# A change to a kernel

A Trainium2 kernel in Tile for eight cores. Each change is traced through the code before it is run; then its result is given, and at the end why.

## The reference

~~~python
import numpy as np
import jax
import jax.numpy as jnp
def _softmax(x, axis=-1):
    return jax.nn.softmax(x, axis=axis)
def _gelu(x):
    return jax.nn.gelu(x, approximate=True)
def _silu(x):
    return jax.nn.silu(x)
def _sigmoid(x):
    return jax.nn.sigmoid(x)
def _layernorm(x, axis=-1, eps=1e-05):
    m = jnp.mean(x, axis=axis, keepdims=True)
    v = jnp.var(x, axis=axis, keepdims=True)
    return (x - m) / jnp.sqrt(v + eps)
def _scatter_add(tgt, idx, src, axis=0):
    return tgt.at[idx].add(src)
def _segment_sum(src, seg, n):
    return jax.ops.segment_sum(src, seg, n)
kernel_name = 'mk_prb_d1_jaxref_r8_5c19c8'
def setup_float32(seed: int=0):
    np.random.seed(seed)
    _w = jnp.asarray
    def _L0_attn_setup():
        import jax, jax.numpy as jnp
        import numpy as np
        D_MODEL = 256
        N_HEADS = 16
        HEAD_DIM = D_MODEL // N_HEADS
        B, T = (2, 256)
        key = jax.random.key(0)
        ks = jax.random.split(key, 9)
        s = 0.02
        x = jax.random.normal(ks[0], (B, T, D_MODEL), dtype=jnp.float32)
        Wq = jax.random.normal(ks[1], (N_HEADS, D_MODEL, HEAD_DIM), dtype=jnp.float32) * s
        bq = jax.random.normal(ks[2], (N_HEADS, HEAD_DIM), dtype=jnp.float32) * s
        Wk = jax.random.normal(ks[3], (N_HEADS, D_MODEL, HEAD_DIM), dtype=jnp.float32) * s
        bk = jax.random.normal(ks[4], (N_HEADS, HEAD_DIM), dtype=jnp.float32) * s
        Wv = jax.random.normal(ks[5], (N_HEADS, D_MODEL, HEAD_DIM), dtype=jnp.float32) * s
        bv = jax.random.normal(ks[6], (N_HEADS, HEAD_DIM), dtype=jnp.float32) * s
        Wo = jax.random.normal(ks[7], (D_MODEL, D_MODEL), dtype=jnp.float32) * s
        bo = jax.random.normal(ks[8], (D_MODEL,), dtype=jnp.float32) * s
        return {'x': x, 'Wq': Wq, 'bq': bq, 'Wk': Wk, 'bk': bk, 'Wv': Wv, 'bv': bv, 'Wo': Wo, 'bo': bo}
    _L0_attn_in = _L0_attn_setup()
    def _L0_ffn_setup():
        import jax, jax.numpy as jnp
        import numpy as np
        NUM_EXPERTS = 8
        TOP_K = 2
        HIDDEN = 256
        INTER = 256
        SWIGLU_LIMIT = 7.0
        BATCH, SEQ = (4, 256)
        key = jax.random.key(0)
        k0, k1, k2, k3, k4 = jax.random.split(key, 5)
        x = jax.random.normal(k0, (BATCH, SEQ, HIDDEN), jnp.float32)
        Wr = jax.random.normal(k1, (HIDDEN, NUM_EXPERTS), jnp.float32) * 0.02
        Wg = jax.random.normal(k2, (NUM_EXPERTS, HIDDEN, INTER), jnp.float32) * 0.02
        Wu = jax.random.normal(k3, (NUM_EXPERTS, HIDDEN, INTER), jnp.float32) * 0.02
        Wd = jax.random.normal(k4, (NUM_EXPERTS, INTER, HIDDEN), jnp.float32) * 0.02
        return {'hidden_states': x, 'Wr': Wr, 'Wg': Wg, 'Wu': Wu, 'Wd': Wd}
    _L0_ffn_in = _L0_ffn_setup()
    _d = {'L0_attn_x': _L0_attn_in['x'], 'L0_attn_Wq': _L0_attn_in['Wq'], 'L0_attn_bq': _L0_attn_in['bq'], 'L0_attn_Wk': _L0_attn_in['Wk'], 'L0_attn_bk': _L0_attn_in['bk'], 'L0_attn_Wv': _L0_attn_in['Wv'], 'L0_attn_bv': _L0_attn_in['bv'], 'L0_attn_Wo': _L0_attn_in['Wo'], 'L0_attn_bo': _L0_attn_in['bo'], 'L0_ffn_Wr': _L0_ffn_in['Wr'], 'L0_ffn_Wg': _L0_ffn_in['Wg'], 'L0_ffn_Wu': _L0_ffn_in['Wu'], 'L0_ffn_Wd': _L0_ffn_in['Wd']}
    _x0 = _d['L0_attn_x']
    _d['L0_attn_x'] = jax.random.normal(jax.random.fold_in(jax.random.key(0), 1), (2, 1024, 256), dtype=_x0.dtype)
    del _x0
    return _d
def reference_float32(L0_attn_x, L0_attn_Wq, L0_attn_bq, L0_attn_Wk, L0_attn_bk, L0_attn_Wv, L0_attn_bv, L0_attn_Wo, L0_attn_bo, L0_ffn_Wr, L0_ffn_Wg, L0_ffn_Wu, L0_ffn_Wd):
    def _L0_attn_ref(x, Wq, bq, Wk, bk, Wv, bv, Wo, bo):
        import jax, jax.numpy as jnp
        import numpy as np
        D_MODEL = 256
        N_HEADS = 16
        HEAD_DIM = D_MODEL // N_HEADS
        B, T = (2, 256)
        Bn, Tn, C = x.shape
        H, _, D = Wq.shape
        scale = D ** (-0.5)
        q = jnp.einsum('btc,hcd->bhtd', x, Wq) + bq[None, :, None, :]
        k = jnp.einsum('btc,hcd->bhtd', x, Wk) + bk[None, :, None, :]
        v = jnp.einsum('btc,hcd->bhtd', x, Wv) + bv[None, :, None, :]
        scores = jnp.einsum('bhtd,bhsd->bhts', q, k) * scale
        neg = jnp.finfo(scores.dtype).min
        causal = jnp.triu(jnp.full((Tn, Tn), neg, dtype=scores.dtype), k=1)
        probs = jax.nn.softmax(scores + causal, axis=-1)
        y = jnp.einsum('bhts,bhsd->bhtd', probs, v)
        y = y.transpose(0, 2, 1, 3).reshape(Bn, Tn, H * D)
        return y @ Wo + bo
    def _L0_ffn_ref(hidden_states, Wr, Wg, Wu, Wd):
        import jax, jax.numpy as jnp
        import numpy as np
        NUM_EXPERTS = 8
        TOP_K = 2
        HIDDEN = 256
        INTER = 256
        SWIGLU_LIMIT = 7.0
        BATCH, SEQ = (4, 256)
        router_logits = jnp.einsum('bsh,he->bse', hidden_states, Wr)
        topk_logits, selected = jax.lax.top_k(router_logits, TOP_K)
        router_probs = jax.nn.softmax(topk_logits, axis=-1)
        out = jnp.zeros_like(hidden_states)
        for e in range(NUM_EXPERTS):
            w_e = jnp.where(selected == e, router_probs, 0.0).sum(axis=-1, keepdims=True)
            g = jnp.einsum('bsh,hi->bsi', hidden_states, Wg[e])
            g = jnp.clip(jax.nn.silu(g), -SWIGLU_LIMIT, SWIGLU_LIMIT)
            u = jnp.einsum('bsh,hi->bsi', hidden_states, Wu[e])
            h = jnp.einsum('bsi,ih->bsh', g * u, Wd[e])
            out = out + h * w_e
        return out
    x = L0_attn_x
    xn = _layernorm(x, axis=-1)
    x = x + _L0_attn_ref(xn, L0_attn_Wq, L0_attn_bq, L0_attn_Wk, L0_attn_bk, L0_attn_Wv, L0_attn_bv, L0_attn_Wo, L0_attn_bo) + _L0_ffn_ref(xn, L0_ffn_Wr, L0_ffn_Wg, L0_ffn_Wu, L0_ffn_Wd)
    return x
_drawn_inputs = setup_float32
def setup_float32(seed=0):
    import zlib
    import numpy as np
    out = dict(_drawn_inputs(seed))
    spreads = {}
    factors = {'L0_attn_Wq': 8.0,
     'L0_attn_bq': 8.0,
     'L0_attn_Wk': 8.0,
     'L0_attn_bk': 64.0,
     'L0_attn_Wv': 6.421,
     'L0_attn_bv': 8.0,
     'L0_attn_Wo': 5.035,
     'L0_attn_bo': 9.348,
     'L0_ffn_Wr': 5.46,
     'L0_ffn_Wg': 4.738,
     'L0_ffn_Wu': 4.684,
     'L0_ffn_Wd': 4.687}
    for name, (base, spread) in spreads.items():
        noise = np.random.default_rng([zlib.crc32(name.encode()), seed]).standard_normal(out[name].shape)
        drawn = base * np.exp(spread * noise) if base else spread * noise
        out[name] = jnp.asarray(drawn.astype(out[name].dtype))
    for name, factor in factors.items():
        out[name] = (out[name] * factor).astype(out[name].dtype)
    return out
def setup_inputs():
    return {k: jnp.asarray(v).astype(jnp.bfloat16) for k, v in setup_float32(0).items()}
def reference(**inputs):
    out = reference_float32(**{k: v.astype(jnp.float32) for k, v in inputs.items()})
    return jax.tree.map(lambda v: v.astype(jnp.bfloat16), out)
~~~

## The kernel

This version passes the check below.

~~~python
import concourse.bass as bass
import concourse.tile as tile
from concourse import mybir
from concourse.libnrt import PhysicalAddress, get_dma_mask_from_physical, logical_to_physical_core_id
F32, BF16, U32 = mybir.dt.float32, mybir.dt.bfloat16, mybir.dt.uint32
AF, ALU, AX = mybir.ActivationFunctionType, mybir.AluOpType, mybir.AxisListType
POOL = mybir.EngineType.Pool
ORDERED = {POOL, mybir.EngineType.PE, mybir.EngineType.Activation, mybir.EngineType.DVE, mybir.EngineType.SP}
SHIFT = 26.0
AHEAD = 3
EPS = 1e-5
def input_shard_spec():
    grp = ("core_b", "hbm")
    return {
        "L0_attn_x": ("core_a", grp, None),
        "L0_attn_Wq": (grp, None, None),
        "L0_attn_bq": (grp, None),
        "L0_attn_Wk": (grp, None, None),
        "L0_attn_bk": (grp, None),
        "L0_attn_Wv": (grp, None, None),
        "L0_attn_bv": (grp, None),
    }
def bcast(ap, pos, n):
    a = list(ap.ap)
    a.insert(pos, [0, n])
    return bass.AP(tensor=ap.tensor, offset=ap.offset, ap=a)
def peers(arm):
    base = arm.logical - arm.logical % 8
    out = []
    for r in range(8):
        phys = logical_to_physical_core_id(base + r, arm.node_id_4, trn_type="TRN2")
        out.append((PhysicalAddress.from_phys(phys, node_id=arm.node_id_4), phys))
    return arm.logical % 8, out
def split_engines(mask, taken, n):
    mine = [e for e in range(16) if (mask & ~taken) >> e & 1][:n]
    assert len(mine) == n
    return sum(1 << e for e in mine)
def kernel(tc: tile.TileContext, ins: dict, outs: list) -> None:
    nc = tc.nc
    out = outs[0]
    x = ins["L0_attn_x"]
    with (
        tc.tile_pool(name="const", bufs=1) as cp,
        tc.tile_pool(name="work", bufs=2) as wp,
        tc.tile_pool(name="pt", bufs=6) as ptp,
        tc.tile_pool(name="hbm", bufs=1, space=bass.MemoryType.DRAM) as hp,
        tc.tile_pool(name="ps_s", bufs=3, space=bass.MemoryType.PSUM) as ps_s,
        tc.tile_pool(name="ps_a", bufs=1, space=bass.MemoryType.PSUM) as ps_a,
        tc.tile_pool(name="ps_m", bufs=3, space=bass.MemoryType.PSUM) as ps_m,
        tc.tile_pool(name="ps_o", bufs=1, space=bass.MemoryType.PSUM) as ps_o,
    ):
        xT = [cp.tile([128, 4, 2, 128], BF16, name=f"xT{c}") for c in range(2)]
        y_rx = [cp.tile([128, 256], BF16, name=f"y_rx{c}") for c in range(2)]
        out_rx = cp.tile([128, 8, 2, 256], BF16, name="out_rx")
        nc.gpsimd.memset(out_rx[:, 0:4].bitcast(U32), 0)
        nc.vector.memset(out_rx[:, 4:8].bitcast(U32), 0)
        with (
            tc.collective(
                replica_groups=[list(range(8))],
                shared_outs=[xT[0][:], xT[1][:], y_rx[0][:], y_rx[1][:], out_rx[:]],
                sems=6,
            ) as cc,
            tc.manual_schedule(engines=ORDERED),
        ):
            w_hbm = hp.tile([8, 256], BF16, name="w_hbm")
            body(tc, nc, cc, ins, out, w_hbm, cp, wp, ptp, ps_s, ps_a, ps_m, ps_o, xT, y_rx, out_rx)
def body(tc, nc, cc, ins, out, w_hbm, cp, wp, ptp, ps_s, ps_a, ps_m, ps_o, xT, y_rx, out_rx):
    s_x, s_y, s_o = cc.sems[0:2], cc.sems[2:4], cc.sems[4:6]
    x_sb = cp.tile([128, 2, 256], BF16, name="x_sb")
    nc.sync.dma_start(out=x_sb[:, 0, :], in_=ins["L0_attn_x"][0, 0:128, :])
    nc.scalar.dma_start(out=x_sb[:, 1, :], in_=ins["L0_attn_x"][0, 128:256, :])
    scr = cp.tile([128, 2], F32, name="scr")
    nc.vector.memset(scr[:], 1.0)
    nc.scalar.activation(out=scr[:, 0:1], in_=scr[:, 1:2], func=AF.Sqrt)
    wq = cp.tile([128, 2, 4, 32], BF16, name="wq")
    wk = cp.tile([128, 2, 4, 32], BF16, name="wk")
    wv = cp.tile([128, 2, 4, 16], BF16, name="wv")
    brow = cp.tile([1, 2, 4, 32], BF16, name="brow")
    ident = cp.tile([128, 128], BF16, name="ident")
    ones = cp.tile([128, 128], BF16, name="ones")
    qz = [cp.tile([128, 4, 512], BF16, name=f"qz{c}") for c in range(2)]
    nc.gpsimd.memset(wk[:].bitcast(U32), 0)
    nc.gpsimd.memset(wq[:].bitcast(U32), 0)
    nc.vector.memset(ones[:], 1.0)
    nc.gpsimd.affine_select(out=ident[:], in_=ones[:], pattern=[[1, 128]], compare_op=ALU.is_equal, fill=0.0, base=0, channel_multiplier=-1)
    nc.vector.memset(brow[:].bitcast(U32), 0)
    nc.vector.memset(brow[:, 0, :, 16:17], 1.0)
    nc.vector.memset(brow[:, 1, :, 16:17], -4.0 * SHIFT)
    for c in range(2):
        nc.gpsimd.memset(qz[c][:].bitcast(U32), 0)
    vaug = cp.tile([128, 8, 4, 17], BF16, name="vaug")
    nc.vector.memset(vaug[:, :, :, 16:17], 1.0)
    iota8 = cp.tile([128, 8], F32, name="iota8")
    for e in range(8):
        nc.vector.memset(iota8[:, e:e + 1], float(e))
    eps = cp.tile([128, 1], F32, name="eps")
    nc.vector.memset(eps[:], EPS)
    wg, wu, wd = [], [], []
    wo = cp.tile([128, 2, 256], BF16, name="wo")
    bo = cp.tile([128, 256], BF16, name="bo")
    bv = cp.tile([128, 64], BF16, name="bv")
    wr = cp.tile([128, 2, 8], BF16, name="wr")
    def load_pair(lst, nm, e, gate=None):
        w = cp.tile([128, 4, 256], BF16, name=f"{nm}{e}")
        if gate is not None:
            nc.gpsimd.tensor_copy(w[0:1, 0, 0:1], gate)
        nc.sync.dma_start(out=w[:], in_=ins[f"L0_ffn_{nm}"][e:e + 2, :, :].rearrange("e (k p) n -> p (e k) n", p=128))
        lst.extend([w[:, 0:2, :], w[:, 2:4, :]])
    load_pair(wg, "Wg", 0)
    load_pair(wu, "Wu", 0)
    nc.sync.dma_start(out=wr[:], in_=ins["L0_ffn_Wr"][:, :].rearrange("(k p) e -> p k e", p=128))
    for k in range(2):
        nc.sync.dma_start(out=wk[:, k, :, 0:16], in_=ins["L0_attn_Wk"][:, k * 128:(k + 1) * 128, :].rearrange("h p d -> p h d"))
    for k in range(2):
        nc.sync.dma_start(out=wq[:, k, :, 0:16], in_=ins["L0_attn_Wq"][:, k * 128:(k + 1) * 128, :].rearrange("h p d -> p h d"))
    nc.sync.dma_start(out=brow[:, 0, :, 0:16], in_=ins["L0_attn_bq"][:, :].rearrange("(one h) d -> one h d", one=1))
    nc.sync.dma_start(out=brow[:, 1, :, 0:16], in_=ins["L0_attn_bk"][:, :].rearrange("(one h) d -> one h d", one=1))
    for k in range(2):
        nc.sync.dma_start(out=wv[:, k, :, :], in_=ins["L0_attn_Wv"][:, k * 128:(k + 1) * 128, :].rearrange("h p d -> p h d"))
    nc.sync.dma_start(out=bv[:], in_=bcast(ins["L0_attn_bv"][:, :].rearrange("h d -> (h d)"), 0, 128))
    stats = cp.tile([128, 2, 6], F32, name="stats")
    mv = cp.tile([128, 2, 2], F32, name="mv")
    rstd = cp.tile([128, 2], F32, name="rstd")
    nmean = cp.tile([128, 2], F32, name="nmean")
    xn = cp.tile([128, 2, 256], BF16, name="xn")
    xmine = cp.tile([128, 2, 2, 128], BF16, name="xmine")
    xr = cp.tile([128, 2, 2, 128], BF16, name="xr")
    def send_x(c):
        for arm in tc.SwitchCoreId([POOL], n=256):
            r, pa = peers(arm)
            me = pa[r][1]
            tr, taken = [], 0
            for g in range(4):
                to, phys = pa[r - r % 4 + g]
                m = split_engines(get_dma_mask_from_physical(me, phys), taken, 4)
                taken |= m
                tr.append(bass.RemoteDMATransfer(dma_engine_mask=m, srcs=[xmine[:, c]], dsts=[bass.Dst(xT[c][:, r % 4, :, :], rid=to.rid, pnc=to.pnc, write_sem=s_x[c].sem)]))
            cc.remote_dma_fused(tr)
    def norm_stats(t):
        nc.vector.bn_stats(stats[:, t, :], x_sb[:, t, :])
        nc.vector.bn_aggr(mv[:, t, :], stats[:, t, :])
        nc.scalar.activation(out=rstd[:, t:t + 1], in_=mv[:, t, 1:2], func=AF.Sqrt, bias=eps[:])
    def norm_apply(t):
        nc.vector.reciprocal(rstd[:, t:t + 1], rstd[:, t:t + 1])
        nc.vector.tensor_scalar(out=xn[:, t, :], in0=x_sb[:, t, :], scalar1=mv[:, t, 0:1], scalar2=rstd[:, t:t + 1], op0=ALU.subtract, op1=ALU.mult)
    def turn(dst, src, t, copy):
        p = ps_m.tile([128, 2, 128], BF16, tag="m")
        for k in range(2):
            nc.tensor.transpose(p[:, k, :], src[:, t, k * 128:(k + 1) * 128], ident[:])
        copy(dst[:, t], p[:])
    wb = cp.tile([128, 8, 256], BF16, name="wb")
    webT = cp.tile([8, 256], BF16, name="webT")
    def make_wb():
        p = ps_m.tile([8, 256], BF16, tag="m")
        for c in range(2):
            nc.tensor.transpose(p[:, c * 128:(c + 1) * 128], web[:, c, :], ident[:])
        nc.vector.tensor_copy(webT[:], p[:])
    def load_wb():
        nc.sync.dma_start(out=w_hbm[:], in_=webT[:])
        load_pair(wd, "Wd", 2)
        for j in range(2):
            nc.sync.dma_start(out=wb[:, 4 * j:4 * j + 4, :], in_=bcast(w_hbm[4 * j:4 * j + 4, :], 0, 128))
    kT = cp.tile([128, 4, 2, 128], BF16, name="kT")
    qT = [cp.tile([128, 512], BF16, name=f"qT{c}") for c in range(2)]
    def do_k(c):
        p = ps_m.tile([128, 512], F32, tag="m")
        for k in range(2):
            nc.tensor.matmul(p[:], lhsT=wk[:, k, :, :], rhs=xT[c][:, :, k, :], start=(k == 0), stop=(k == 1))
        nc.scalar.activation(out=kT[:, :, c, :], in_=p[:].rearrange("p (g t) -> p g t", g=4), func=AF.Identity, bias=bqf[:, 1:2])
    def do_q(c):
        p = ps_m.tile([128, 512], F32, tag="m")
        for k in range(2):
            nc.tensor.matmul(p[:], lhsT=wq[:, k, :, :], rhs=xT[c][:, :, k, :], start=(k == 0), stop=(k == 1))
        nc.vector.tensor_scalar(out=qT[c][:], in0=p[:], scalar1=bqf[:, 0:1], scalar2=None, op0=ALU.add)
    def spread_q(c, hs):
        for h in hs:
            nc.vector.tensor_copy(qz[c][32 * h:32 * h + 32, h, :], qT[c][32 * h:32 * h + 32, :])
    def do_v(c):
        p = ps_m.tile([128, 4, 64], F32, tag="m")
        for g in range(4):
            for k in range(2):
                nc.tensor.matmul(p[:, g, :], lhsT=xT[c][:, g, k, :], rhs=wv[:, k, :, :], start=(k == 0), stop=(k == 1))
        nc.vector.tensor_tensor(out=vaug[:].rearrange("p (g c) h e -> p g c h e", c=2)[:, :, c, :, 0:16], in0=p[:].rearrange("p g (h d) -> p g h d", h=4), in1=bcast(bv[:].rearrange("p (h d) -> p h d", h=4), 1, 4), op=ALU.add)
    mo = ps_o.tile([128, 2, 256], F32, tag="mo")
    state = {"first": True}
    def acc_mo(c, lhsT, rhs):
        nc.tensor.matmul(mo[:, c, :], lhsT=lhsT, rhs=rhs, start=state["first"], stop=True, skip_group_check=True)
        state["first"] = False
    def moe_up(e, c):
        p = ps_m.tile([128, 2, 2, 128], F32, tag="m")
        for j, w in enumerate((wg, wu)):
            for m in range(2):
                for k in range(2):
                    nc.tensor.matmul(p[:, j, m, :], lhsT=w[e][:, k, m * 128:(m + 1) * 128], rhs=xmine[:, c, k, :], start=(k == 0), stop=(k == 1))
        th = wp.tile([128, 2, 128], BF16, tag="th", bufs=3)
        nc.scalar.activation(out=th[:], in_=p[:, 0], func=AF.Tanh, scale=0.5)
        return p, th
    def moe_act(p, th):
        h = wp.tile([128, 2, 128], F32, tag="h")
        nc.vector.scalar_tensor_tensor(out=h[:], in0=th[:], scalar=1.0, in1=p[:, 0], op0=ALU.add, op1=ALU.mult)
        a = wp.tile([128, 2, 128], BF16, tag="a", bufs=7)
        nc.vector.scalar_tensor_tensor(out=a[:], in0=h[:], scalar=14.0, in1=p[:, 1], op0=ALU.min, op1=ALU.mult)
        return a
    def moe_weigh(e, c, a):
        aw = wp.tile([128, 2, 128], BF16, tag="aw", bufs=7)
        nc.vector.tensor_tensor(out=aw[:], in0=a[:], in1=bcast(wb[:, e, c * 128:(c + 1) * 128], 1, 2), op=ALU.mult)
        return aw
    def moe_down(e, c, a):
        for m in range(2):
            acc_mo(c, a[:, m, :], wd[e][:, m, :])
    todo = [(e, c) for c in range(2) for e in range(8)]
    raw, pend = [], []
    have_wb = []
    def weigh():
        while raw and have_wb:
            e, c, a = raw.pop(0)
            pend.append((e, c, moe_weigh(e, c, a)))
    def downs(n=2):
        for _ in range(min(n, len(pend))):
            moe_down(*pend.pop(0))
    def moe_next():
        ups = None
        if todo:
            e, c = todo.pop(0)
            ups = moe_up(e, c)
        downs()
        if ups:
            raw.append((e, c, moe_act(*ups)))
        weigh()
    pl = ps_a.tile([128, 3, 8], F32, tag="acc")
    norm_stats(0)
    norm_stats(1)
    norm_apply(0)
    norm_apply(1)
    for t in range(2):
        turn(xr, x_sb, t, nc.scalar.copy)
    nc.scalar.activation(out=scr[:, 0:1], in_=rstd[:, 0:1], func=AF.Exp)
    turn(xmine, xn, 0, nc.vector.tensor_copy)
    send_x(0)
    turn(xmine, xn, 1, nc.vector.tensor_copy)
    send_x(1)
    for c in range(2):
        for k in range(2):
            nc.tensor.matmul(pl[:, c, :], lhsT=xr[:, c, k, :], rhs=wr[:, k, :], start=(k == 0), stop=(k == 1))
    for k in range(2):
        nc.tensor.matmul(pl[:, 2, :], lhsT=ones[:], rhs=wr[:, k, :], start=(k == 0), stop=(k == 1))
    nc.vector.tensor_scalar(out=nmean[:], in0=mv[:, :, 0], scalar1=-1.0, scalar2=None, op0=ALU.mult)
    cs = cp.tile([128, 8], F32, name="cs")
    nc.vector.tensor_copy(cs[:], pl[:, 2, :])
    lg = cp.tile([128, 2, 8], F32, name="lg")
    for c in range(2):
        nc.vector.scalar_tensor_tensor(out=lg[:, c, :], in0=cs[:], scalar=nmean[:, c:c + 1], in1=pl[:, c, :], op0=ALU.mult, op1=ALU.add)
    for c in range(2):
        nc.vector.tensor_scalar(out=lg[:, c, :], in0=lg[:, c, :], scalar1=rstd[:, c:c + 1], scalar2=None, op0=ALU.mult)
    top = cp.tile([128, 2, 8], F32, name="top")
    idx = cp.tile([128, 2, 8], U32, name="idx")
    for c in range(2):
        nc.vector.max_with_indices(out_max=top[:, c, :], out_indices=idx[:, c, :], in_=lg[:, c, :])
    idf = cp.tile([128, 2, 2], F32, name="idf")
    cc.wait_inc(s_x[0], 16, acquire=[xT[0][:]])
    load_pair(wd, "Wd", 0, gate=xT[0][0:1, 0, 0, 0:1])
    load_pair(wg, "Wg", 2)
    load_pair(wu, "Wu", 2)
    first = [(todo.pop(0), None) for _ in range(2)]
    first = [(em, moe_up(*em)) for em, _ in first]
    pb = ps_s.tile([128, 2], F32, tag="s")
    for j in range(2):
        nc.tensor.matmul(pb[:, j:j + 1], lhsT=brow[:, j, :, :], rhs=ones[0:1, 0:1], start=True, stop=True)
    (e, c), ups = first[0]
    raw.append((e, c, moe_act(*ups)))
    wt = cp.tile([128, 2, 2], F32, name="wt")
    nc.vector.tensor_tensor(out=wt[:, :, 1], in0=top[:, :, 1], in1=top[:, :, 0], op=ALU.subtract)
    nc.scalar.activation(out=wt[:, :, 1], in_=wt[:, :, 1], func=AF.Exp)
    nc.vector.tensor_copy(idf[:], idx[:, :, 0:2])
    den = cp.tile([128, 2], F32, name="den")
    nc.vector.tensor_scalar(out=den[:], in0=wt[:, :, 1], scalar1=1.0, scalar2=2.0, op0=ALU.add, op1=ALU.mult)
    nc.vector.reciprocal(wt[:, :, 0], den[:])
    nc.vector.tensor_tensor(out=wt[:, :, 1], in0=wt[:, :, 1], in1=wt[:, :, 0], op=ALU.mult)
    bqf = cp.tile([128, 2], F32, name="bqf")
    nc.vector.tensor_copy(bqf[:], pb[:])
    we = cp.tile([128, 2, 8], F32, name="we")
    we2 = cp.tile([128, 2, 8], F32, name="we2")
    web = cp.tile([128, 2, 8], BF16, name="web")
    for c in range(2):
        nc.gpsimd.tensor_scalar(out=we[:, c, :], in0=iota8[:], scalar1=idf[:, c, 0:1], scalar2=wt[:, c, 0:1], op0=ALU.is_equal, op1=ALU.mult)
        nc.gpsimd.tensor_scalar(out=we2[:, c, :], in0=iota8[:], scalar1=idf[:, c, 1:2], scalar2=wt[:, c, 1:2], op0=ALU.is_equal, op1=ALU.mult)
    nc.gpsimd.tensor_tensor(out=web[:], in0=we[:], in1=we2[:], op=ALU.add)
    accs = {}
    def scores(c, kb, h0, hs, i0):
        n = 4 - i0
        s = ps_s.tile([128, hs, n * 128], F32, tag="s")
        for hh in range(hs):
            nc.tensor.matmul(s[:, hh, :], lhsT=kT[:, kb // 2, kb % 2, :], rhs=qz[c][:, h0 + hh, i0 * 128:512], start=True, stop=True)
        p = ptp.tile([128, hs, n * 128], BF16, tag="p")
        nc.scalar.activation(out=p[:], in_=s[:], func=AF.Exp, scale=0.25)
        if 2 * i0 + c == kb:
            nc.gpsimd.affine_select(out=p[:, :, 0:128], in_=p[:, :, 0:128], pattern=[[0, hs], [1, 128]], compare_op=ALU.is_ge, fill=0.0, base=0, channel_multiplier=-1)
        return p
    def pv(c, kb, h0, hs, i0, p):
        first = c not in accs
        if first:
            accs[c] = ps_a.tile([128, 4, 68], F32, tag="acc", name=f"acc{c}")
        for hh in range(hs):
            h = h0 + hh
            for i in range(4 - i0):
                nc.tensor.matmul(accs[c][:, i0 + i, h * 17:(h + 1) * 17], lhsT=p[:, hh, i * 128:(i + 1) * 128], rhs=vaug[:, kb, h, :], start=first, stop=True, skip_group_check=True)
                first = False
    def send_y(c):
        a4 = accs[c][:].rearrange("p i (h e) -> p (i h) e", e=17)
        rec = wp.tile([128, 16], F32, tag="rec")
        nc.vector.reciprocal(rec[:], a4[:, :, 16])
        y = wp.tile([128, 4, 64], BF16, tag="y")
        nc.vector.tensor_tensor(out=y[:].rearrange("p i (h d) -> p (i h) d", d=16), in0=a4[:, :, 0:16], in1=bcast(rec[:], 2, 16), op=ALU.mult)
        for arm in tc.SwitchCoreId([POOL], n=256):
            r, pa = peers(arm)
            me = pa[r][1]
            g = r % 4
            tr, taken = [], 0
            for i in range(4):
                to, phys = pa[r - g + i]
                m = split_engines(get_dma_mask_from_physical(me, phys), taken, 4)
                taken |= m
                tr.append(bass.RemoteDMATransfer(dma_engine_mask=m, srcs=[y[:, i, :]], dsts=[bass.Dst(y_rx[c][:, 64 * g:64 * g + 64], rid=to.rid, pnc=to.pnc, write_sem=s_y[c].sem)]))
            cc.remote_dma_fused(tr)
    ov = out.rearrange("b (g c p) d -> p (b g) c d", g=4, c=2)
    out_sb = cp.tile([128, 2, 256], BF16, name="out_sb")
    xbo = cp.tile([128, 2, 256], F32, name="xbo")
    yT = [cp.tile([128, 2, 128], BF16, name=f"yT{c}") for c in range(2)]
    def turn_y(c):
        cc.wait_inc(s_y[c], 16, acquire=[y_rx[c][:]])
        p = ps_m.tile([128, 2, 128], BF16, tag="m")
        for k in range(2):
            nc.tensor.transpose(p[:, k, :], y_rx[c][:, k * 128:(k + 1) * 128], ident[:])
        nc.vector.tensor_copy(yT[c][:], p[:])
    def project(c):
        for k in range(2):
            acc_mo(c, yT[c][:, k, :], wo[:, k, :])
    def finish(c):
        nc.vector.tensor_tensor(out=out_sb[:, c, :], in0=mo[:, c, :], in1=xbo[:, c, :], op=ALU.add)
        for arm in tc.SwitchCoreId([POOL], n=256):
            r, pa = peers(arm)
            me = pa[r][1]
            to, phys = pa[0]
            m = split_engines(get_dma_mask_from_physical(me, phys), 0, 8)
            cc.remote_dma_fused([bass.RemoteDMATransfer(dma_engine_mask=m, srcs=[out_sb[:, c, :]], dsts=[bass.Dst(out_rx[:, r, c, :], rid=to.rid, pnc=to.pnc, write_sem=s_o[c].sem)])])
            if r == 0:
                cc.wait_inc(s_o[c], 64, acquire=[out_rx[:]])
        nc.sync.dma_start(out=ov[:, :, c, :], in_=out_rx[:, :, c, :])
    steps = []
    for c, kbs in ((0, (0, 2, 4, 6, 1, 3, 5)), (1, (0, 1, 2, 3, 4, 5, 7, 6))):
        for kb in kbs:
            i0 = max(0, (kb - c + 1) // 2)
            hs = (1, 1, 2, 4)[i0]
            for h0 in range(0, 4, hs):
                steps.append((c, kb, h0, hs, i0))
    n = len(steps)
    last_e = max(i for i, st in enumerate(steps) if st[0] == 0)
    do_k(0)
    do_q(0)
    spread_q(0, range(4))
    make_wb()
    (e, c), ups = first[1]
    raw.append((e, c, moe_act(*ups)))
    load_wb()
    live = [scores(*steps[j]) for j in range(AHEAD)]
    for e in range(4, 8, 2):
        load_pair(wg, "Wg", e)
        load_pair(wu, "Wu", e)
        load_pair(wd, "Wd", e)
        if e == 4:
            nc.sync.dma_start(out=bo[:], in_=bcast(ins["L0_attn_bo"][:], 0, 128))
    nc.sync.dma_start(out=wo[:], in_=ins["L0_attn_Wo"][:, :].rearrange("(k p) n -> p k n", p=128))
    do_v(0)
    at = {}
    def on(i, *fs):
        at.setdefault(i, []).extend(fs)
    for j in range(6):
        on(1 + 3 * j, moe_next)
    for j in range(6):
        on(last_e + 2 + 3 * j, moe_next)
    on(2, lambda: cc.wait_inc(s_x[1], 16, acquire=[xT[1][:]]), lambda: do_k(1))
    on(3, lambda: do_v(1))
    on(8, lambda: have_wb.append(1), weigh)
    on(9, lambda: nc.gpsimd.tensor_tensor(out=xbo[:], in0=x_sb[:], in1=bcast(bo[:], 1, 2), op=ALU.add))
    on(11, lambda: do_q(1))
    on(12, lambda: spread_q(1, (0, 1)))
    on(14, lambda: spread_q(1, (2, 3)))
    on(last_e - 1, downs)
    on(last_e + 1, downs)
    on(last_e + 7, lambda: turn_y(0))
    on(last_e + 9, lambda: project(0))
    on(last_e + 10, lambda: finish(0))
    for i, st in enumerate(steps):
        pv(*st, live[i])
        if i == last_e:
            send_y(0)
        if i + AHEAD < n:
            live.append(scores(*steps[i + AHEAD]))
        for f in at.get(i, ()):
            f()
    send_y(1)
    while todo or raw or pend:
        moe_next()
    turn_y(1)
    project(1)
    finish(1)
~~~

## The check

Each version is built for the chip and then run in the instruction-level simulator with its race detector on. The run must end, and the outputs must be finite and agree with the reference within bounds. A version can fail by a data race, a semaphore race, a deadlock, NaN or inf, wrong values, a read of memory that it has not written, or a refusal by the build. The simulator fills memory that was never written with NaN and refuses most reads of bytes that still belong to an earlier tile. Tile gives a tile its slot at its first write; tiles of one tag take their slots in the order in which the code first writes them, while other ready work may be reordered; a deadlock over slots is found when the kernel is built.

## Change 1, to the kernel above

~~~diff
--- before.py
+++ after.py
@@ -232,8 +232,14 @@
     norm_stats(1)
     norm_apply(0)
     norm_apply(1)
+    warm = ps_s.tile([128, 512], F32, tag="s", name="warm")
+    def warm_pe(n):
+        for _ in range(n):
+            nc.tensor.matmul(warm[:], lhsT=ones[:], rhs=ones[:, 0:1].to_broadcast([128, 512]), start=True, stop=True)
+    warm_pe(4)
     for t in range(2):
         turn(xr, x_sb, t, nc.scalar.copy)
+    warm_pe(2)
     nc.scalar.activation(out=scr[:, 0:1], in_=rstd[:, 0:1], func=AF.Exp)
     turn(xmine, xn, 0, nc.vector.tensor_copy)
     send_x(0)
@@ -347,7 +353,7 @@
                 cc.wait_inc(s_o[c], 64, acquire=[out_rx[:]])
         nc.sync.dma_start(out=ov[:, :, c, :], in_=out_rx[:, :, c, :])
     steps = []
-    for c, kbs in ((0, (0, 2, 4, 6, 1, 3, 5)), (1, (0, 1, 2, 3, 4, 5, 7, 6))):
+    for c, kbs in ((0, (0, 2, 4, 6, 1, 3, 5)), (1, (0, 1, 2, 3, 5, 7, 4, 6))):
         for kb in kbs:
             i0 = max(0, (kb - c + 1) // 2)
             hs = (1, 1, 2, 4)[i0]
@@ -374,10 +380,10 @@
     at = {}
     def on(i, *fs):
         at.setdefault(i, []).extend(fs)
-    for j in range(6):
+    for j in range(5):
         on(1 + 3 * j, moe_next)
-    for j in range(6):
-        on(last_e + 2 + 3 * j, moe_next)
+    for j in range(7):
+        on(last_e + 3 * j, moe_next)
     on(2, lambda: cc.wait_inc(s_x[1], 16, acquire=[xT[1][:]]), lambda: do_k(1))
     on(3, lambda: do_v(1))
     on(8, lambda: have_wb.append(1), weigh)
@@ -385,8 +391,6 @@
     on(11, lambda: do_q(1))
     on(12, lambda: spread_q(1, (0, 1)))
     on(14, lambda: spread_q(1, (2, 3)))
-    on(last_e - 1, downs)
-    on(last_e + 1, downs)
     on(last_e + 7, lambda: turn_y(0))
     on(last_e + 9, lambda: project(0))
     on(last_e + 10, lambda: finish(0))
@@ -399,8 +403,8 @@
         for f in at.get(i, ()):
             f()
     send_y(1)
-    while todo or raw or pend:
-        moe_next()
+    moe_next()
     turn_y(1)
+    downs(9)
     project(1)
     finish(1)
~~~

### Trace

1. The diff, hunk by hunk.
 - Hunk 1: a new PSUM tile `warm` [128, 512] F32, pool `ps_s`, tag "s", with four plus two matmuls from `ones`, placed around the two `turn(xr, ...)` calls.
 - Hunk 2: the key-block order for c = 1 becomes 0, 1, 2, 3, 5, 7, 4, 6. It touches `scores`, `pv`, `kT`, `vaug` and `accs[1]`.
 - Hunk 3: the `moe_next` hooks change from six plus six to five plus seven, the second group starting at `last_e`.
 - Hunk 4: the two `downs` hooks near `last_e` are removed.
 - Hunk 5: the tail loop `while todo or raw or pend` becomes one `moe_next()`, and `downs(9)` is added after `turn_y(1)`.

2. Hunk 1, operands. `lhsT=ones[:]` is [128, 128] BF16 and `ones[:, 0:1].to_broadcast([128, 512])` is a moving operand of 512 columns with partition step one row and a free step of 0. The output is 512 F32, 2048 bytes, exactly one bank, which the Trainium skill's PSUM page gives as the limit of one matmul. Who writes `ones`? `nc.vector.memset(ones[:], 1.0)` comes earlier in `body` and covers all 128 columns, so the read is of written bytes and Tile orders PE behind DVE.

3. Hunk 1, slots. PSUM banks are `ps_s` 3, `ps_a` 1, `ps_m` 3 and `ps_o` 1, eight in all; `warm` adds a tile and no slot. First writes under tag "s" now run `warm`, `pb`, then the scores tiles. Could `warm` hold its slot too long? Its last accessor is the sixth matmul, before `send_x(0)` in the code, and nothing reads it. The slots go `warm` 0, `pb` 1, scores 0 in slot 2, scores 1 in slot 0, scores 2 in slot 1. Scores 2 needs `pb` released, which happens at `nc.vector.tensor_copy(bqf[:], pb[:])`, earlier in the code than `do_k(0)`. No cycle arises.

4. Does `warm` disturb another accumulation? Each warm matmul has `start=True` and clears written-bits in its own bank only. `mo` and `pl` lie in other pools and thus other banks. The transposes into `ps_m` also use other banks. Closed.

5. Hunk 2, step counts. For c = 0, `i0 = (kb + 1) // 2` gives 0, 1, 2, 3, 1, 2, 3 for kbs 0, 2, 4, 6, 1, 3, 5, with steps 4, 4, 2, 1, 4, 2, 1: 18 steps, so `last_e = 17`. For c = 1, `i0 = kb // 2` gives 0, 0, 1, 1, 2, 3, 2, 3 with steps 4, 4, 4, 4, 2, 1, 2, 1: 22 steps, so n = 40, indices 0 to 39.

6. Does the new order break the accumulation or the mask? The first step for c = 1 is still kb = 0, whose first matmul carries `start=first`; later column ranges find clear bits and overwrite, then add. The mask test `2 * i0 + c == kb` holds for kb 1, 3, 5, 7 and fails for 0, 2, 4, 6, as causality needs. The sum over blocks does not depend on order. Data: odd `vaug` blocks come from `do_v(1)` at step 3, and `pv` with kb = 1 is first at step 11. `qz[1]` is spread at steps 12 and 14, and the first `scores` for c = 1 is index 18, issued at step 15. Closed.

7. Hunk 3, hook indices. The first group is 1, 4, 7, 10, 13. The second is 17, 20, 23, 26, 29, 32, 35. All are below 40, so 12 calls fire in the loop, the same number as before.

8. Buffers through the hooks. At step 8 `raw` holds (0,0), (1,0) and the three from steps 1, 4, 7: five `a` tiles against `bufs=7`. `weigh` makes five `aw` against 7. Step 10: two downs, one added, `pend` 4. Step 13: 3. Step 17: 2. Step 20: 1. From then on each call drains one and adds one, so it stays 1 through step 35. The rings never fill.

9. Is c = 0 complete before `finish(0)` at step 27? Ups run (2,0) at 1, (3,0) at 4, (4,0) at 7, (5,0) at 10, (6,0) at 13 and (7,0) at 17. Downs run (0),(1) at 10, (2),(3) at 13, (4),(5) at 17 and (6),(7) at 20. All eight are in `mo[:, 0, :]` by step 20, `project(0)` is at 26 and `finish(0)` at 27. Removing the two `downs` hooks therefore leaves chunk 0 complete.

10. Is c = 1 complete before `finish(1)`? `todo = [(e, c) for c in range(2) for e in range(8)]` has 16 entries. `first = [(todo.pop(0), None) for _ in range(2)]` takes two, leaving 14. Each `moe_next` takes exactly one:
 - after step 17: 8 left, (0,1) to (7,1);
 - steps 20, 23, 26, 29, 32, 35 take (0,1) to (5,1): 2 left;
 - the single tail `moe_next()` takes (6,1): 1 left.
 The former `while todo or raw or pend` ran until the list was empty; its replacement runs once.

11. Can `downs(9)` make up for it? It loops `for _ in range(min(n, len(pend)))` and only calls `moe_down(*pend.pop(0))`. At that point `pend` holds one entry, (6,1). It never touches `todo`. Thus (7,1) has no `moe_up`, no activation, no weighting and no down projection. The count agrees: 5 weighed at step 8, 9 at steps 10 to 35, 1 in the tail make 15 of 16.

12. Size of the loss. Every core runs the same list, so on each core its second 128 tokens lack expert 7. `web` gives expert 7 a nonzero weight for tokens whose top two include it, about a quarter of them. With `Wg` and `Wu` near 0.095 and `Wd` near 0.094, g and u spread about 1.5, and the expert's output is of order one before a weight around one half. The reference sums all of `range(NUM_EXPERTS)`. The error is comparable with the output itself on roughly an eighth of all tokens, well above BF16 rounding.

13. Does anything stop the run first? `mo` for chunk 1 is still written by (0,1) to (6,1) and `project(1)`, so `finish(1)` reads written, finite PSUM. The unused slices `wg[7]`, `wu[7]` and `wd[7]` belong to pairs whose other half is read, and their loads need no consumer. The waits `s_x` 16, `s_y` 16 and `s_o` 64 and their senders are untouched. Moving `downs(9)` after `turn_y(1)` only reorders PE work; `turn_y(1)` uses `ps_m`, and the last `moe_act` releases its tile without needing that down.

14. Weighing: the warm-up tile, slots and key order close. The one fault, certain on every schedule, is that (7,1) stays in `todo`. The run should end with finite outputs that miss one expert for half the tokens, and the comparison should reject them as wrong values.

Verdict before the run: it gives wrong values (chance of passing: 2 in 100).

### Result

The version gave wrong values.

~~~text
AssertionError: relative error 1.246955e-01 > 2e-2
assert 0.12469546744160011 < 0.02
~~~

## Trying a fix

Steps 10 and 11 found it: one tail `moe_next()` after 12 hooked calls consumes 13 of 14 entries, so (7, 1) stays in `todo` and `downs(9)` cannot reach it. The relative error 1.246955e-01 against 2e-2 fits that missing expert. The tail must run until `todo` is empty.

~~~diff
--- before.py
+++ after.py
@@ -404,5 +404,6 @@
             f()
     send_y(1)
-    moe_next()
+    while todo:
+        moe_next()
     turn_y(1)
     downs(9)
~~~

After step 35 two entries are left and `pend` holds one. The loop runs twice: it takes (6, 1), then (7, 1), and each call drains the earlier entry and weighs the new one, since `have_wb` is set. `downs(9)` then adds (7, 1) before `project(1)` and `finish(1)`, making 16 of 16. The extra call uses one more `ps_m` tile, which its `moe_act` releases, and keeps the `a` and `aw` rings far below 7. A second hidden fault in the new order or in `warm` looks unlikely. Chance of passing: 95 in 100.

The patched version passed the check.

The run confirms that the tail loop supplies the missing pair; it does not test the new key order or `warm` alone, and the patched version was not run on a chip. The patch cures the fault. It gives up part of the change's shorter tail: two `moe_next` calls stand between `send_y(1)` and `turn_y(1)`, not one. A sixth call in the first hook group, at step 16, is another place, untested.

## Why change 1 failed

The deciding rule comes from the code: after `first` has taken its two pairs, only `moe_next` pops `todo`, one pair per call, while `downs` pops `pend` alone. Before the change the tail loop tested all three lists, so the number of hooks could not leave a pair in `todo`. Nothing else guards the sum: everything that `finish(1)` reads is written and finite. A chip would compute the same incomplete sum.

The trace in hindsight. The forecast before the first run was right. Steps 10 and 11 decided it.

Step 3's slot numbers are an illustration; the code fixes only three slots and the order of first writes.

Step 12's sizes ("about 1.5", "an eighth") are estimates; the measured error confirms only that the loss exceeds the bound. The result supports step 13's conclusion, since the run reached the comparison. Step 13 is false where it calls `wg[7]`, `wu[7]` and `wd[7]` unused: the pair (7, 0) reads all three, its up projections at step 17 and its down projection at step 20.

The patched version keeps the warm-up tile, the new key order, the moved hooks and `downs(9)`, and passes with them together. That agrees with steps 3, 4, 6 and 9, though no run tested any of these hunks alone.

To carry over. When a drain loop over a work list is replaced by a fixed number of calls, count the items against every remaining call that pops one, and check which list a helper such as `downs` empties before relying on it for the rest.
